# A change to a kernel

A Trainium2 kernel in Tile for eight cores. Each change is traced through the code before it is run; then its result is given, and at the end why.

## The inputs

From the reference program:

~~~python
kernel_name = 'mk_decoder_preln_d1_seqx_r4_0f9d7a'
~~~

The reference program's inputs, by name, type and shape, before any split over the cores:

~~~text
x: bfloat16 [8, 512, 256]
ctx_512: bfloat16 [8, 64, 128]
L0_attn_Wk: bfloat16 [256, 256]
L0_attn_Wr: bfloat16 [256, 256]
L0_attn_Wo: bfloat16 [256, 256]
L0_attn_time_decay: bfloat16 [256]
L0_attn_time_first: bfloat16 [256]
L0_xattn_Wq: bfloat16 [256, 256]
L0_xattn_bq: bfloat16 [256]
L0_xattn_Wk: bfloat16 [128, 256]
L0_xattn_bk: bfloat16 [256]
L0_xattn_Wv: bfloat16 [128, 256]
L0_xattn_bv: bfloat16 [256]
L0_xattn_Wo: bfloat16 [256, 256]
L0_xattn_bo: bfloat16 [256]
L0_ffn_phi_w: bfloat16 [2048, 256]
L0_ffn_phi_b: bfloat16 [2048]
L0_ffn_expert_w: bfloat16 [64, 256, 256]
L0_ffn_expert_b: bfloat16 [64, 256]
~~~

## The kernel

This version passes the check below. Parts that the changes do not touch are left out, as marked.

~~~python
import concourse.tile as tile
import concourse.bass as bass
from concourse import mybir
from concourse.libnrt import PhysicalAddress
from concourse.replica_groups import get_dma_mask_from_physical, logical_to_physical_core_id
BF = mybir.dt.bfloat16
F32 = mybir.dt.float32
I32 = mybir.dt.int32
A = mybir.AluOpType
F = mybir.ActivationFunctionType
AX = mybir.AxisListType
# ... lines 12 to 17 stand in the diff
        "x": (ALL8, None, None),
        "ctx_512": (ALL8, None, None),
        "L0_ffn_expert_w": (ALL8, None, None),
        "L0_ffn_expert_b": (ALL8, None),
    }
def kernel(tc, ins, outs):
# ... lines 24 to 38 left out
        self.key, self.reserve, self.ops, self.left, self.end, self.slot = key, reserve, 0, 0, 0.0, None
# ... lines 40 to 42 left out
class _Sched:
    def __init__(self, PS):
        self.PS, self.ops, self.wr, self.rd, self.nb = PS, [], {}, {}, 0
    def bank(self, reserve=0):
        self.nb += 1
        return _Bank(f"ps{self.nb}", reserve)
    def op(self, eng, cost, fn, r="", w="", ps=(), lat=0.0, at=0.0):
        o = _Op()
        o.eng, o.cost, o.fn, o.lat, o.at, o.ps, o.idx = eng, cost, fn, lat, at, ps, len(self.ops)
        deps = set()
        rk, wk = r.split(), w.split()
        for k in rk:
            assert k in self.wr, k
            deps.add(self.wr[k])
        for k in wk:
            if k in self.wr:
                deps.add(self.wr[k])
            deps.update(self.rd.get(k, ()))
        for k in rk:
            self.rd.setdefault(k, []).append(o)
        for k in wk:
            self.wr[k] = o
            self.rd[k] = []
        deps.discard(o)
        o.deps, o.r, o.w = deps, rk, wk
        for b in ps:
            b.left += 1
        self.ops.append(o)
# ... lines 71 to 78 stand in the diff
        for o in self.ops:
            for d in o.deps:
                succ[d].append(o)
        for o in reversed(self.ops):
            prio[o] = o.cost + o.lat + max([prio[x] + self.gap(o, x) for x in succ[o]], default=0.0)
        left = {o: len(o.deps) for o in self.ops}
        rdy = {o: o.at for o in self.ops}
        avail = [o for o in self.ops if not left[o]]
        free = {}
# ... lines 88 to 90 left out
        while avail:
# ... lines 92 to 94 left out
            for o in avail:
                t = max(free.get(o.eng, 0.0), rdy[o])
# ... lines 97 to 135 left out
    def f(self, b):
        if b.f32 is None:
            b.f32 = self.PS.tile([128, 512], F32, tag=f"bank{b.slot}", name=b.key, bufs=1)
        return b.f32
# ... lines 140 to 147 left out
class _Gather:
    def __init__(self, tc, dsts, mark_dst, mark_src):
# ... lines 150 to 152 left out
        self.cc = self.block.__enter__()
        self.cc.remote_dma_broadcast_einops(mark_dst[:], mark_src, remote_sem=self.cc.sems[-1], repeat="R p f -> S p R f")
        self.cc.wait_inc(self.cc.sems[-1], 16, acquire=[mark_dst[:]])
    def send(self, i, src):
        cc, dst, sem = self.cc, self.dsts[i], self.cc.sems[i]
        for arm in self.tc.SwitchCoreId([ET.Pool], n=128):
            rank = arm.logical % 8
            cc.remote_dma(dst[:, rank, :], src[:], remote_sem=sem, **_route(arm, 0))
            if rank == 0:
                phys = [logical_to_physical_core_id(arm.logical + r) for r in range(8)]
                cc.wait_inc(sem, sum(get_dma_mask_from_physical(a, phys[0]).bit_count() for a in phys), acquire=[dst[:]])
# ... lines 164 to 166 left out
def _fast(tc, nc, ins, out, C, PS, flag):
    v, s, g, te = nc.vector, nc.scalar, nc.gpsimd, nc.tensor
    S = _Sched(PS)
    f, hb, op = S.f, S.h, S.op
    n_t = [0]
    def sb(shape, dt, name=None):
# ... lines 173 to 180 stand in the diff
    ctx = sb([64, 128], BF, "ctx")
    Wkx, Wvx = sb([128, 256], BF, "Wkx"), sb([128, 256], BF, "Wvx")
    Wqx, Wox = sb([128, 2, 256], BF, "Wqx"), sb([128, 2, 256], BF, "Wox")
    phin = sb([128, 16, 256], BF, "phin")
    phs = sb([128, 2, 256], BF, "phs")
    rbv, rbo = sb([1, 256], BF, "rbv"), sb([1, 512], BF, "rbo")
    reb = sb([4, 2, 256], BF, "reb")
    We = sb([128, 8, 2, 256], BF, "We")
# ... lines 189 to 191 left out
    phv_in = wv2("L0_ffn_phi_w")
    bo1 = ins["L0_xattn_bo"][:].unsqueeze(0)
    def load(q, key, o, i, at):
        eng = {"SP": nc.sync, "S": s, "G": g}[q]
        op(q, 0.5, lambda: eng.dma_start(out=o, in_=i), w=key, lat=max(at - 1.0, 1.8), at=0.0)
    ident = sb([128, 128], BF, "ident")
    eps = sb([128, 2], F32, "eps")
    ones = sb([128, 128], BF, "ones")
    maskK = sb([128, 8], BF, "maskK")
    sel4 = sb([4, 4, 32], BF, "sel4")
    m32 = sb([128, 32], BF, "m32")
    z2x, z3x = sb([128, 4, 257], BF, "z2x"), sb([128, 4, 257], BF, "z3x")
    sa, sbb = sb([128, 2, 513], BF, "sa"), sb([128, 2, 513], BF, "sbb")
    fl = sb([128, NFL], F32, "fl")
    Vbd = sb([128, 8, 32], BF, "Vbd")
    fgs = [sb([128, 8, 256], BF, f"fg{i}") for i in range(4)]
    Xs = [sb([128, 8, 258], BF, f"Xs{h}") for h in range(2)]
    Xr = [sb([128, 8, 258], BF, f"Xr{h}") for h in range(2)]
    s.preload_act_table_set("natural_log_exp_and_others")
    g.memset(ident[:], 0.0)
    g.affine_select(out=ident[:], in_=ident[:], compare_op=A.not_equal, fill=1.0, base=0,
                    pattern=[[-1, 128]], channel_multiplier=1)
# ... lines 214 to 234 left out
    nc.sync.dma_start(out=reb[:], in_=ins["L0_ffn_expert_b"].rearrange("(h n) d -> n h d", h=2))
    nc.sync.dma_start(out=We[:], in_=ins["L0_ffn_expert_w"].rearrange("n (a p) h -> p n a h", p=128))
    pid = nc.sync.partition_id()
    nc.sync.dma_start(out=phs[:], in_=ins["L0_ffn_phi_w"][bass.ds(pid * 256, 256), :].rearrange("(a p) c -> p a c", p=128))
    for t, ks in ((2.5, "x0"), (3.4, "x1"), (2.6, "ident"), (3.1, "Wk"), (3.9, "Wr"), (6.6, "rows"), (4.0, "ctx"),
                  (4.5, "Wkx"), (5.0, "Wqx"), (5.4, "Wvx"), (7.4, "phin0"), (9.0, "phin1"), (9.4, "Wo"), (9.8, "Wox"),
                  (10.2, "rbv"), (10.8, "rbo"), (11.0, "reb"), (14.3, "We"), (18.0, "phs")):
        op("L" + ks, 0.0, lambda: None, w=ks, at=t)
    op("G", 2.6, lambda: None, at=2.0)
    def c0(fn, w, eng="V", cost=0.08):
        op(eng, cost, fn, w=w, at=0.3)
    c0(lambda: v.memset(eps[:, 0:1], 1e-5), "eps0")
    c0(lambda: v.memset(eps[:, 1:2], 0.25e-5), "eps1")
    c0(lambda: v.memset(ones[:], 1.0), "ones", cost=0.14)
    c0(lambda: v.memset(m32[:], 0.0), "m32")
    c0(lambda: v.memset(m32[0:64, 0:16], 1.0), "m32")
    c0(lambda: v.memset(m32[64:128, 16:32], 1.0), "m32")
    c0(lambda: v.memset(Vbd[:], 0.0), "Vbd", cost=0.14)
    op("G", 0.14, lambda: g.affine_select(out=maskK[:], in_=ones[:, 0:8], compare_op=A.is_ge, fill=0.0, base=0,
                                          pattern=[[-16, 8]], channel_multiplier=1), r="ones", w="maskK")
    op("G", 0.14, lambda: g.affine_select(out=maskK[:], in_=maskK[:], compare_op=A.is_ge, fill=0.0, base=15,
                                          pattern=[[16, 8]], channel_multiplier=-1), r="maskK", w="maskK")
    op("G", 0.26, lambda: g.affine_select(out=sel4[:], in_=ones[0:4, :].rearrange("p (a b) -> p a b", a=4),
                                          compare_op=A.is_equal, fill=0.0, base=0, pattern=[[-1, 4], [0, 32]],
                                          channel_multiplier=1), r="ones", w="sel4")
    op("G", 0.08, lambda: g.memset(z2x[:, :, 256:257], 1.0), w="z2one")
    op("G", 0.08, lambda: g.memset(z3x[:, :, 256:257], 1.0), w="z3one")
    op("G", 0.08, lambda: g.memset(sa[:, :, 0:1], 0.0), w="sa0c")
    op("G", 0.08, lambda: g.memset(sbb[:, :, 0:1], 0.0), w="sb0c")
    thr = sb([128, NFL], F32, "thr")
    for lo, hi, t in ((0, 2, 8000.0), (2, 4, 2.0 ** 60), (4, 6, 2.7), (6, 14, 1e16), (14, 15, 3.2), (15, 16, 64.0)):
        op("G", 0.08, lambda lo=lo, hi=hi, t=t: g.memset(thr[:, lo:hi], t), w=f"thr{lo}")
    for i in range(4):
        op("G", 1.1, lambda i=i: g.memset(fgs[i][:], 0.0), w=f"fg{i}", at=14.0)
    op("G", 0.08, lambda: g.memset(Xs[1][:, :, 256:258], 0.0), w="Xs1p")
    def layernorm(xin, xkey, ps, zx, zT, c, ext, zk, zone, zcost):
        st, mv, rs = sb([128, 2, 6], F32), sb([128, 2, 2], F32), sb([128, 2], F32)
        for j in range(2):
            op("V", 0.34, lambda j=j: v.bn_stats(out=st[:, j, :], in_=xin(j)), r=xkey, w=f"{zk}st{j}", ps=ps)
        for j in range(2):
            op("V", 0.08, lambda j=j: v.bn_aggr(out=mv[:, j, :], in_=st[:, j, :]), r=f"{zk}st{j}", w=f"{zk}mv{j}")
        op("S", 0.19, lambda: s.activation(out=rs[:], in_=mv[:, :, 1], func=F.Ln, bias=eps[:, 0:1], scale=1.0),
           r=f"{zk}mv0 {zk}mv1 eps0", w=f"{zk}ln")
        op("S", 0.1, lambda: s.activation(out=rs[:], in_=rs[:], func=F.Exp, scale=-0.5), r=f"{zk}ln", w=f"{zk}rs")
        p = S.bank()
        for j in range(2):
            i = 2 * c + j
            op("V", zcost, lambda j=j, i=i: v.tensor_scalar(out=zx[:, i, 0:256], in0=xin(j), scalar1=mv[:, j, 0:1],
                                                            scalar2=rs[:, j:j + 1], op0=A.subtract, op1=A.mult),
               r=f"{xkey} {zk}rs {zk}mv{j}", w=f"{zk}{i}", ps=ps)
            def tr(j=j, i=i):
                for a in range(2):
                    o = a * (128 + ext)
                    te.transpose(hb(p)[:, a * 256 + j * 128:a * 256 + (j + 1) * 128], zx[:, i, o:o + 128], ident[:])
            op("PE", 2 * TR, tr, r=f"{zk}{i} ident" + zone, w=f"{p.key}.{j}", ps=[p])
        op("S", 0.48, lambda: s.copy(out=zT[:, :, 256 * c:256 * c + 256],
                                     in_=hb(p)[:, 0:512].rearrange("p (a t) -> p a t", a=2)),
# ... lines 292 to 296 left out
    def transpose_w(n, key):
        p = S.bank()
        def tr():
            for a in range(2):
                for b in range(2):
                    te.transpose(hb(p)[:, (b * 2 + a) * 128:(b * 2 + a + 1) * 128], wkvW[:, n, a, b * 128:(b + 1) * 128],
                                 ident[:])
# ... lines 304 to 312 left out
    op("V", 0.09, lambda: v.tensor_copy(out=vec[:], in_=hb(pt)[:, 0:24]), r=pt.key, w="vec", ps=[pt])
    td, tf, bq, bk, phib = (vec[:, 0:2], vec[:, 2:4], vec[:, 4:6], vec[:, 6:8], vec[:, 8:24])
    dec = sb([128, 2], F32, "dec")
    op("S", 0.1, lambda: s.activation(out=dec[:], in_=td, func=F.Exp), r="vec", w="dec_")
    op("S", 0.1, lambda: s.activation(out=dec[:], in_=dec[:], func=F.Exp, scale=-1.0), r="dec_", w="dec")
    eu = fl[:, 4:6]
    op("S", 0.1, lambda: s.activation(out=eu, in_=tf, func=F.Exp), r="vec", w="eu")
    dg = sb([128, 2, 128], BF, "dg")
    for h in range(2):
        op("V", 0.16, lambda h=h: v.tensor_scalar(out=dg[:, h, :], in0=ident[:], scalar1=eu[:, h:h + 1], scalar2=2.7,
                                                  op0=A.mult, op1=A.min), r="eu ident", w=f"dg{h}")
# ... lines 324 to 327 left out
                                              accum_out=nck[:, a:a + 1]), r="Wk", w=f"nsq{a}")
    op("S", 0.1, lambda: s.activation(out=nck[:], in_=nck[:], func=F.Ln, bias=eps[:, 0:1], scale=256.0),
       r="nsq0 nsq1 eps0", w="nckl")
    op("S", 0.1, lambda: s.activation(out=nck[:], in_=nck[:], func=F.Exp, scale=0.5), r="nckl", w="ncke")
    op("V", 0.07, lambda: v.tensor_scalar(out=nck[:], in0=nck[:], scalar1=-1.0, scalar2=29.0, op0=A.mult, op1=A.add),
       r="ncke", w="nckm")
    op("V", 0.07, lambda: v.tensor_scalar(out=nck[:], in0=nck[:], scalar1=0.0, scalar2=None, op0=A.min), r="nckm", w="nck")
    outT = sb([128, 2, 512], BF, "outT")
    def wkv(c):
        ts_ = slice(256 * c, 256 * c + 256)
        nx = slice(256 * c + 1, 256 * c + 257)
        pr = [S.bank(), S.bank()]
        for n in range(2):
            def mm(n=n):
                for h in range(2):
                    for a in range(2):
                        te.matmul(f(pr[n])[:, h * 256:(h + 1) * 256], lhsT=wT[:, n, a, h * 128:(h + 1) * 128],
                                  rhs=z1T[:, a, ts_], start=a == 0, stop=a == 1)
            op("PE", 4 * MM(256), mm, r=f"wT{n} z1T{c}", w=pr[n].key, ps=[pr[n]])
        kp, rp = pr
        ek, vv, er, kv = (sb([128, 2, 256], BF) for _ in range(4))
        er1, den = sb([128, 512], BF), sb([128, 512], F32)
        for h in range(2):
            op("S", 0.36, lambda h=h: s.activation(out=ek[:, h, :], in_=f(kp)[:, h * 256:(h + 1) * 256], func=F.Exp,
                                                   bias=nck[:, h:h + 1], scale=1.0), r=f"{kp.key} nck", w=f"ek{c}{h}", ps=[kp])
        op("S", 0.48, lambda: s.copy(out=fv(vv), in_=f(rp)[:]), r=rp.key, w=f"vv{c}", ps=[rp])
        op("S", 0.57, lambda: s.activation(out=fv(er), in_=f(rp)[:], func=F.Exp, scale=-1.0, accum_out=fl[:, c:c + 1]),
           r=rp.key, w=f"er{c}", ps=[rp])
        op("V", 0.2, lambda: v.tensor_scalar(out=er1[:], in0=fv(er), scalar1=8100.0, scalar2=1.0, op0=A.min, op1=A.add),
           r=f"er{c}", w=f"er1{c}")
        lam = lambda h: dec[:, h:h + 1].to_broadcast([128, 256])
        ini = lambda t, h: 0.0 if c == 0 else t[:, h, 256 * c:256 * c + 1]
        for h in range(2):
            op("V", 0.62, lambda h=h: v.tensor_tensor_scan(out=sbb[:, h, nx], data0=lam(h), data1=ek[:, h, :],
                                                           initial=ini(sbb, h), op0=A.mult, op1=A.add),
               r=f"ek{c}{h} dec sb0c" + (f" sb{h}0" if c else ""), w=f"sb{h}{c}")
        for h in range(2):
            op("G", 0.58, lambda h=h: g.tensor_tensor(out=kv[:, h, :], in0=ek[:, h, :], in1=vv[:, h, :], op=A.mult),
               r=f"ek{c}{h} vv{c}", w=f"kv{c}{h}")
            op("V", 0.62, lambda h=h: v.tensor_tensor_scan(out=sa[:, h, nx], data0=lam(h), data1=kv[:, h, :],
                                                           initial=ini(sa, h), op0=A.mult, op1=A.add),
               r=f"kv{c}{h} dec sa0c" + (f" sa{h}0" if c else ""), w=f"sa{h}{c}")
        pd, pn = S.bank(), S.bank()
        for p, e, st, ek_, sk in ((pd, ek, sbb, "ek", "sb"), (pn, kv, sa, "kv", "sa")):
            for h in range(2):
                def mm(h=h, p=p, e=e, st=st):
                    o = f(p)[:, h * 256:(h + 1) * 256]
                    te.matmul(o, lhsT=dg[:, h, :], rhs=e[:, h, :], start=True, stop=False)
                    te.matmul(o, lhsT=ident[:], rhs=st[:, h, ts_], start=False, stop=True)
                op("PE", 2 * MM(256), mm, r=f"dg{h} ident {ek_}{c}{h} {sk}{h}{c} {sk}0c", w=f"{p.key}.{h}", ps=[p])
        op("V", 0.6, lambda: v.scalar_tensor_tensor(out=den[:], in0=f(pd)[:], scalar=1e-25, in1=er1[:], op0=A.max,
                                                        op1=A.mult),
           r=f"er1{c} {pd.key}.0 {pd.key}.1", w=f"den{c}", ps=[pd])
# ... lines 381 to 383 left out
        op("V", 0.6, lambda: v.tensor_tensor(out=outT[:, :, ts_], in0=f(pn)[:].rearrange("p (h t) -> p h t", h=2),
                                             in1=den[:].rearrange("p (h t) -> p h t", h=2), op=A.mult),
           r=f"rden{c} {pn.key}.0 {pn.key}.1", w=f"outT{c}", ps=[pn])
# ... lines 387 to 395 left out
    op("V", 0.13, lambda: v.tensor_copy(out=ctxT[:], in_=hb(pc_)[:, 0:64].unsqueeze(1).to_broadcast([128, 2, 64])),
       r=pc_.key, w="ctxT", ps=[pc_])
# ... lines 398 to 403 left out
        op("V", 0.19, lambda a=a: v.tensor_scalar(out=kT[:, a, :], in0=f(pk)[:, a * 64:(a + 1) * 64], scalar1=bk[:, a:a + 1],
                                                  scalar2=0.25, op0=A.add, op1=A.mult), r=f"{pk.key} vec", w=f"kT{a}", ps=[pk])
    op("V", 0.2, lambda: v.tensor_reduce(out=km[:], in_=kT[:], axis=AX.X, op=A.add), r="kT0 kT1", w="km_")
    op("V", 0.07, lambda: v.tensor_scalar(out=km[:], in0=km[:], scalar1=1.0 / 64, scalar2=None, op0=A.mult), r="km_", w="km")
    for a in range(2):
        op("V", 0.16, lambda a=a: v.tensor_scalar(out=kc[:, a, :], in0=kT[:, a, :], scalar1=km[:, a:a + 1], scalar2=None,
                                                  op0=A.subtract), r=f"kT{a} km", w=f"kc{a}")
        op("G", 1.0, lambda a=a: g.tensor_tensor(out=Kbd[:, a], in0=kc[:, a, :].unsqueeze(1).to_broadcast([128, 8, 64]),
                                                 in1=maskK[:].unsqueeze(2).to_broadcast([128, 8, 64]), op=A.mult),
           r=f"kc{a} maskK", w=f"Kbd{a}")
# ... lines 414 to 423 left out
        op("V", 0.06, lambda a=a, pa=pa: v.tensor_copy(out=wq0[:, a:a + 1], in_=pa()[:, 128:129]), r=pq.key, w=f"wq0{a}", ps=[pq])
        op("V", 0.19, lambda a=a, pa=pa: v.tensor_scalar(out=WqT[:, a, 0:128], in0=pa()[:, 0:128], scalar1=wq0[:, a:a + 1],
                                                         scalar2=None, op0=A.subtract), r=f"{pq.key} wq0{a}", w=f"WqTa{a}", ps=[pq])
        op("V", 0.19, lambda a=a, pa=pa: v.tensor_scalar(out=WqT[:, a, 128:255], in0=pa()[:, 129:256], scalar1=wq0[:, a:a + 1],
                                                         scalar2=None, op0=A.subtract), r=f"{pq.key} wq0{a}", w=f"WqTb{a}", ps=[pq])
        op("V", 0.06, lambda a=a: v.tensor_copy(out=WqT[:, a, 255:256], in_=bq[:, a:a + 1]), r="vec", w=f"WqTc{a}")
    Mq = sb([128, 2, 2, 512], BF, "Mq")
    for a in range(2):
        for b in range(2):
            pm = S.bank()
            op("PE", MM(512), lambda a=a, b=b, pm=pm: te.matmul(
                f(pm)[:], lhsT=WqT[:, a, b * 128:(b + 1) * 128], rhs=Kbd[:, a].rearrange("p h k -> p (h k)"), start=True, stop=True),
               r=f"WqTa{a} WqTb{a} WqTc{a} Kbd{a}", w=pm.key, ps=[pm])
            op("S", 0.48, lambda a=a, b=b, pm=pm: s.copy(out=Mq[:, b, a, :], in_=f(pm)[:]), r=pm.key, w=f"Mq{b}{a}", ps=[pm])
    pv = S.bank()
    def vmm():
        te.matmul(f(pv)[:, 0:256], lhsT=fv(ctxT), rhs=Wvx[:], start=True, stop=False)
        te.matmul(f(pv)[:, 0:256], lhsT=ones[0:1, 0:128], rhs=rbv[:], start=False, stop=True)
    op("PE", 2 * MM(256), vmm, r="ctxT Wvx ones rbv", w=pv.key, ps=[pv])
    for hh in range(2):
        q = slice(64 * hh, 64 * hh + 64)
        op("V", 0.2, lambda hh=hh, q=q: v.tensor_copy(
# ... lines 446 to 455 stand in the diff
        op("G", 0.95, lambda bs=bs: g.tensor_tensor(out=phe[:, bs, 0:256], in0=phin[:, bs, :],
                                                    in1=phin[:, bs, 128:129].to_broadcast([128, 2, 256]), op=A.subtract),
           r=f"phin{b // 4}", w=f"phe{b}")
    op("V", 0.08, lambda: v.tensor_copy(out=phe[:, :, 256], in_=phib), r="vec", w="pheb")
    phiT = sb([128, 2, 2048], BF, "phiT")
    for b in range(2):
        for a in range(2):
            p = S.bank()
            def tr(a=a, b=b, p=p):
                for j in range(8):
                    te.transpose(hb(p)[:, j * 128:(j + 1) * 128], phe[:, b * 8 + j, 129 * a:129 * a + 128], ident[:])
            op("PE", 8 * TR, tr, r=" ".join(f"phe{4 * b + k}" for k in range(4)) + " pheb ident", w=p.key, ps=[p])
            o = phiT[:, a, b * 1024:(b + 1) * 1024]
            if a:
                op("S", 0.9, lambda p=p, o=o: s.copy(out=o, in_=hb(p)[:]), r=p.key, w=f"phiT{a}{b}", ps=[p])
            else:
                op("V", 0.6, lambda p=p, o=o: v.tensor_copy(out=o, in_=hb(p)[:]), r=p.key, w=f"phiT{a}{b}", ps=[p])
    PHI = "phiT00 phiT01 phiT10 phiT11"
# ... lines 474 to 478 left out
    z2T, z3T = sb([128, 2, 512], BF, "z2T"), sb([128, 2, 512], BF, "z3T")
    catT = sb([128, 2, 512], BF, "catT")
    x3 = sb([128, 4, 256], F32, "x3")
    def resid(c, b, more):
        def mm():
            xb = f(b)
            te.matmul(xb[:], lhsT=ident[:], rhs=x[:, 2 * c:2 * c + 2, :].rearrange("p a b -> p (a b)"), start=True, stop=False)
            if more:
                te.matmul(xb[:], lhsT=ones[0:1, 0:128], rhs=rbo[:], start=False, stop=False)
            for j in range(2):
                for a in range(2):
                    te.matmul(xb[:, j * 256:(j + 1) * 256], lhsT=outT[:, a, (2 * c + j) * 128:(2 * c + j + 1) * 128],
                              rhs=wT[:, 2, a, :], start=False, stop=not more and j == 1 and a == 1)
        op("PE", (2 if more else 1) * MM(512) + 4 * MM(256), mm, r=f"x{c} outT{c} wT2 ident ones rbo", w=b.key, ps=[b])
    def stage_b(c):
        ts_ = slice(256 * c, 256 * c + 256)
        xb = S.bank()
        resid(c, xb, False)
        layernorm(lambda j: f(xb)[:, j * 256:(j + 1) * 256], xb.key, [xb], z2x, z2T, c, 1, "z2", " z2one", 0.45)
        x3b = S.bank()
        pc, pd = S.bank(), S.bank()
        for a in range(2):
            for jj in range(2):
                st = S.bank()
                def smm(a=a, jj=jj, st=st):
                    for j2 in range(2):
                        j = jj * 2 + j2
                        for b in range(2):
                            te.matmul(f(st)[:, j2 * 256:(j2 + 1) * 256], lhsT=Mq[:, b, a, j * 128:(j + 1) * 128],
                                      rhs=z2T[:, b, ts_], start=b == 0, stop=b == 1)
                op("PE", 4 * MM(256), smm, r=f"Mq0{a} Mq1{a} z2T{c}", w=st.key, ps=[st])
                P = sb([128, 2, 256], BF)
                fi = 6 + c * 4 + a * 2 + jj
                k = f"P{c}{a}{jj}"
                op("S", 0.57, lambda st=st, P=P, fi=fi: s.activation(out=fv(P), in_=f(st)[:], func=F.Exp, accum_out=fl[:, fi:fi + 1]),
                   r=st.key, w=k, ps=[st])
                def amm(a=a, jj=jj, P=P):
                    for j2 in range(2):
                        j = jj * 2 + j2
                        q = slice(32 * j, 32 * j + 32)
                        te.matmul(f(pd)[q, a * 256:(a + 1) * 256], lhsT=m32[:], rhs=P[:, j2, :], start=True, stop=True,
                                  tile_position=(0, 32 * j))
                        te.matmul(f(pc)[q, a * 256:(a + 1) * 256], lhsT=Vbd[:, a * 4 + j, :], rhs=P[:, j2, :], start=True,
                                  stop=True, tile_position=(0, 32 * j))
                op("PE", 4 * MM(256), amm, r=f"{k} m32 Vbd0 Vbd1", w=f"{pd.key}.{a}{jj} {pc.key}.{a}{jj}", ps=[pd, pc])
        resid(c, x3b, True)
        lr = sb([128, 512], F32)
        al = lambda b: " ".join(f"{b.key}.{a}{j}" for a in range(2) for j in range(2))
        op("V", 0.6, lambda: v.tensor_scalar(out=lr[:], in0=f(pd)[:], scalar1=1e18, scalar2=None, op0=A.min), r=al(pd),
           w=f"cl{c}", ps=[pd])
        op("S", 0.52, lambda: s.activation(out=lr[:], in_=lr[:], func=F.Ln), r=f"cl{c}", w=f"lnd{c}")
        op("S", 0.52, lambda: s.activation(out=lr[:], in_=lr[:], func=F.Exp, scale=-1.0), r=f"lnd{c}", w=f"lr{c}")
        op("V", 0.6, lambda: v.tensor_tensor(out=catT[:, :, ts_], in0=f(pc)[:].rearrange("p (a t) -> p a t", a=2),
                                             in1=lr[:].rearrange("p (a t) -> p a t", a=2), op=A.mult),
# ... lines 533 to 545 left out
    op("V", 0.09, lambda: v.tensor_tensor(out=okc[:], in0=fl[:], in1=thr[:], op=A.is_le),
       r="er0 er1 rden0 rden1 eu fl14 fl15 thr0 thr2 thr4 thr6 thr14 thr15 "
         + " ".join(f"P{c}{a}{j}" for c in range(2) for a in range(2) for j in range(2)), w="okc")
    op("V", 0.09, lambda: v.tensor_reduce(out=okr[:], in_=okc[:], axis=AX.X, op=A.add), r="okc", w="okr")
    op("V", 0.09, lambda: v.tensor_copy(out=Xs[0][:, :, 256:258], in_=okr[:].unsqueeze(2).to_broadcast([128, 8, 2])), r="okr",
       w="Xs0p")
    phv = phiT[:].rearrange("p a (c h e) -> p a h c e", c=8, h=2)
    Ys = [sb([128, 256], BF, f"Ys{h}") for h in range(2)]
    Yg = [sb([128, 8, 256], BF, f"Yg{h}") for h in range(2)]
    Ds, Es, xts = {}, {}, {}
    def lg(i, h):
        E = Es[i, h] = sb([128, 8, 32, 4], BF)
        for c in range(2):
            p = S.bank()
            def mm(c=c, p=p):
                for a in range(2):
                    te.matmul(f(p)[:], lhsT=z3T[:, a, i * 128:(i + 1) * 128], rhs=phv[:, a, h, 4 * c:4 * c + 4, :],
                              start=a == 0, stop=a == 1)
            op("PE", 2 * MM(512), mm, r=f"z3T{i // 2} {PHI}", w=p.key, ps=[p])
            op("S", 0.48, lambda c=c, p=p: s.activation(out=E[:, 4 * c:4 * c + 4].rearrange("q c p n -> q c n p"),
                                                        in_=f(p)[:].rearrange("q (c n p) -> q c n p", c=4, n=4), func=F.Exp),
               r=p.key, w=f"E{i}{h}{c}", ps=[p])
    def dsp(i, h, pool):
        k = f"{i}{h}"
        E = Es[i, h]
        Ef = E[:].rearrange("q c p n -> q c (p n)")
        L, L2 = sb([128, 8, 64], BF), sb([128, 8, 32], BF)
        e, eng, m = ("G", g, 3.2) if pool else ("V", v, 1.0)
        op(e, 0.335 * m, lambda: eng.tensor_tensor(out=L[:], in0=Ef[:, :, 0:64], in1=Ef[:, :, 64:128], op=A.add),
           r=f"E{k}0 E{k}1", w=f"L{k}")
        op(e, 0.2 * m, lambda: eng.tensor_tensor(out=L2[:], in0=L[:, :, 0:32], in1=L[:, :, 32:64], op=A.add),
           r=f"L{k}", w=f"L2{k}")
        dn, rdn = sb([128, 8, 4], F32), sb([128, 8, 4], BF)
# ... lines 579 to 586 stand in the diff
        for i in range(4):
# ... lines 588 to 594 stand in the diff
            o = Xs[h][:, 2 * q:2 * q + 2, 0:256]
            pp = lambda q=q: f(bk_[q])[:].rearrange("q (c d) -> q c d", c=2)
            if q % 2:
                op("V", 0.6, lambda o=o, pp=pp: v.tensor_copy(out=o, in_=pp()), r=bk_[q].key, w=f"Xs{h}{q}", ps=[bk_[q]])
            else:
                op("S", 0.48, lambda o=o, pp=pp: s.copy(out=o, in_=pp()), r=bk_[q].key, w=f"Xs{h}{q}", ps=[bk_[q]])
        def send():
            with tc.collective(replica_groups=GROUPS, shared_outs=[Xr[h][:]], sems=1) as cc:
# ... lines 603 to 638 stand in the diff
            for r in range(8):
                te.matmul(f(pr)[:, 0:256], lhsT=ident[:], rhs=Xr[h][:, r, 0:256], start=r == 0, stop=r == 7)
        op("PE", 8 * MM(256), rsum, r=f"Xr{h} ident", w=pr.key, ps=[pr])
        X, st, mv, rs = sb([128, 256], F32), sb([128, 6], F32), sb([128, 2], F32), sb([128, 2], F32)
        k = f"e{h}"
        op("V", 0.33, lambda: v.tensor_scalar(out=X[:], in0=f(pr)[:, 0:256], scalar1=65000.0, scalar2=-33000.0, op0=A.min, op1=A.max),
           r=pr.key, w=k + "X", ps=[pr])
        op("V", 0.34, lambda: v.bn_stats(out=st[:], in_=X[:]), r=k + "X", w=k + "st")
        op("V", 0.08, lambda: v.bn_aggr(out=mv[:], in_=st[:]), r=k + "st", w=k + "mv")
        op("S", 0.19, lambda: s.activation(out=rs[:, 0:1], in_=mv[:, 1:2], func=F.Ln, bias=eps[:, 1:2], scale=0.25),
           r=k + "mv eps1", w=k + "ln")
        op("S", 0.1, lambda: s.activation(out=rs[:, 0:1], in_=rs[:, 0:1], func=F.Exp, scale=-0.5), r=k + "ln", w=k + "rs")
        op("V", 0.13, lambda: v.tensor_scalar(out=rs[:, 1:2], in0=mv[:, 0:1], scalar1=rs[:, 0:1], scalar2=-1.0, op0=A.mult,
                                              op1=A.mult), r=k + "rs " + k + "mv", w=k + "nb")
        op("S", 0.5, lambda: s.activation(out=X[:], in_=X[:], func=F.Exp, bias=rs[:, 1:2], scale=rs[:, 0:1]),
           r=k + "nb " + k + "rs " + k + "X", w=k + "x1")
        op("S", 0.31, lambda: s.activation(out=X[:], in_=X[:], func=F.Ln, bias=1.0, scale=1.0), r=k + "x1", w=k + "x2")
        op("S", 0.31, lambda: s.activation(out=X[:], in_=X[:], func=F.Exp, scale=-1.0), r=k + "x2", w=k + "x3")
        T = sb([128, 256], BF)
        op("V", 0.2, lambda: v.tensor_scalar(out=T[:], in0=X[:], scalar1=-2.0, scalar2=1.0, op0=A.mult, op1=A.add),
           r=k + "x3", w=k + "T")
        pT, py = S.bank(), S.bank()
        def ttr():
            for a in range(2):
                te.transpose(hb(pT)[:, a * 128:(a + 1) * 128], T[:, a * 128:(a + 1) * 128], ident[:])
        op("PE", 2 * TR, ttr, r=k + "T ident", w=pT.key, ps=[pT])
        TT = sb([128, 2, 128], BF)
        op("V", 0.2, lambda: v.tensor_copy(out=fv(TT), in_=hb(pT)[:, 0:256]), r=pT.key, w=k + "TT", ps=[pT])
        Tv = TT[:].rearrange("d a (p n) -> d a n p", n=4)
        def emm():
            te.matmul(f(py)[:, 0:256], lhsT=fv(sel4), rhs=reb[:, h, :], start=True, stop=False)
            for n in range(4):
                for a in range(2):
                    te.matmul(f(py)[32 * n:32 * n + 32, 0:256], lhsT=Tv[:, a, n, :], rhs=We[:, h * 4 + n, a, :], start=False,
                              stop=a == 1, tile_position=(0, 32 * n))
        op("PE", 9 * MM(256), emm, r=k + "TT sel4 reb We", w=py.key, ps=[py])
        op("V", 0.33, lambda: v.tensor_copy(out=Ys[h][:], in_=f(py)[:, 0:256]), r=py.key, w=f"Ys{h}", ps=[py])
        def send():
            with tc.collective(replica_groups=GROUPS, shared_outs=[Yg[h][:]], sems=1) as cc:
# ... lines 678 to 684 stand in the diff
        op("PE", 0.03, lambda: te.matmul(f(p)[0:1, 0:8], lhsT=ones[:, 0:1], rhs=Xr[0][:, :, 256], start=True, stop=True),
           r="Xr0 ones", w=p.key, ps=[p])
        op("V", 0.08, lambda: v.tensor_reduce(out=tot[:], in_=f(p)[0:1, 0:8], axis=AX.X, op=A.add), r=p.key, w="tot", ps=[p])
        op("V", 0.08, lambda: v.tensor_scalar(out=flag[:], in0=tot[:], scalar1=8 * 128 * NFL - 0.5, scalar2=None, op0=A.is_lt),
           r="tot", w="flag")
    for i, h in ((0, 0), (1, 0), (0, 1), (1, 1)):
        lg(i, h)
        dsp(i, h, True)
    for i, h in ((2, 0), (3, 0)):
        lg(i, h)
        dsp(i, h, False)
    xtilde(0)
    for i, h in ((2, 1), (3, 1)):
# ... lines 698 to 705 stand in the diff
    gat, mark = [], sb([16, 8, 16], BF, "mark")
    op("G", 0.6, lambda: gat.append(_Gather(tc, fgs, mark, ident[0:16, 0:16])), r="Yg0 Yg1 fg0 fg1 fg2 fg3", w="gather")
    for i in range(4):
        c = i // 2
        b = S.bank(2)
        tk = slice(i * 128, (i + 1) * 128)
        for h in range(2):
            def pf(h=h, b=b, i=i, c=c):
# ... lines 714 to 720 stand in the diff
        op("G", 0.3, lambda i=i, fin=fin: gat[0].send(i, fin), r=f"fin{i} fg{i} gather", w=f"fg{i} gather", lat=2.3)
        op("SP", 0.6, lambda i=i, fg=fg: nc.sync.dma_start(out=out.rearrange("b (i p) d -> i p b d", p=128)[i], in_=fg[:]),
           r=f"fg{i}", w=f"out{i}", lat=4.0)
    with tc.manual_schedule(engines={ET.PE, ET.Activation, ET.DVE, ET.Pool, ET.SP}):
        S.run()
def _safe(tc, nc, ins, out, C, W, PS):
    v, s, g, te = nc.vector, nc.scalar, nc.gpsimd, nc.tensor
    def mm(name="mm"):
        return PS.tile([128, 512], F32, tag="mm", name=name, bufs=4)
    def big(name="big"):
        return PS.tile([128, 1024], F32, tag="big", name=name, bufs=2)
    def tps(name="tps"):
        return PS.tile([128, 1024], BF, tag="mm", name=name, bufs=4)
# ... lines 734 to 736 left out
    for n, key in enumerate(("L0_attn_Wk", "L0_attn_Wr", "L0_attn_Wo")):
# ... lines 738 to 758 left out
    phin = C.tile([128, 16, 256], BF, name="phin")
# ... lines 760 to 762 left out
    reb = C.tile([1, 8, 256], BF, name="reb")
    nc.sync.dma_start(out=reb[:], in_=ins["L0_ffn_expert_b"][:, :].unsqueeze(0))
    We = C.tile([128, 8, 2, 256], BF, name="We")
    nc.sync.dma_start(out=We[:], in_=ins["L0_ffn_expert_w"].rearrange("n (a p) h -> p n a h", p=128))
    ident = C.tile([128, 128], BF, name="ident")
    g.memset(ident[:], 0.0)
    g.affine_select(out=ident[:], in_=ident[:], compare_op=A.not_equal, fill=1.0, base=0,
                    pattern=[[-1, 128]], channel_multiplier=1)
    eps = C.tile([128, 1], F32, name="eps")
    v.memset(eps[:], 1e-5)
    ones = C.tile([128, 512], BF, name="ones")
# ... lines 774 to 777 left out
    g.affine_select(out=maskK[:], in_=ones[:, 0:8], compare_op=A.is_ge, fill=0.0, base=0,
                    pattern=[[-16, 8]], channel_multiplier=1)
    g.affine_select(out=maskK[:], in_=maskK[:], compare_op=A.is_ge, fill=0.0, base=15,
                    pattern=[[16, 8]], channel_multiplier=-1)
    maskV = C.tile([128, 4, 128], BF, name="maskV")
    for hh in range(2):
        q = slice(64 * hh, 64 * hh + 64)
        g.affine_select(out=maskV[q], in_=ones[q].rearrange("p (a b) -> p a b", a=4), compare_op=A.is_ge,
                        fill=0.0, base=-16 * hh, pattern=[[-32, 4], [1, 128]], channel_multiplier=0)
        g.affine_select(out=maskV[q], in_=maskV[q], compare_op=A.is_ge,
                        fill=0.0, base=15 + 16 * hh, pattern=[[32, 4], [-1, 128]], channel_multiplier=0)
    selH = C.tile([16, 16, 64], BF, name="selH")
    g.memset(selH[:], 0.0)
    g.affine_select(out=selH[:], in_=selH[:], compare_op=A.not_equal, fill=1.0, base=0,
                    pattern=[[-1, 16], [0, 64]], channel_multiplier=1)
# ... lines 793 to 831 left out
    for h in range(2):
# ... lines 833 to 840 left out
        s.copy(out=k[:], in_=kps[:])
        vv = W.tile([128, 512], BF, tag="vv", name="vv")
        s.copy(out=vv[:], in_=rps[:])
        er = W.tile([128, 512], F32, tag="f1_", name="er")
# ... lines 845 to 860 left out
        sb = W.tile([128, 513], BF, tag="sb", name="sb")
# ... lines 862 to 875 left out
        den = W.tile([128, 512], BF, tag="den", name="den")
        t1 = W.tile([128, 512], BF, tag="t1", name="t1")
# ... lines 878 to 922 left out
    z3T = C.tile([128, 2, 512], BF, name="z3T")
    qT = C.tile([128, 2, 512], BF, name="qT")
    catT = C.tile([128, 2, 512], BF, name="catT")
    for gi in range(2):
# ... lines 927 to 952 left out
        for a in range(2):
            pc = mm("pcat")
            P = W.tile([128, 4, 256], BF, tag="f0", name="P")
# ... lines 956 to 983 left out
    Xs = [C.tile([128, 8, 2, 128], BF, name=f"Xs{h}") for h in range(2)]
    Xr = [C.tile([128, 8, 256], BF, name=f"Xr{h}") for h in range(2)]
    Ys = [C.tile([128, 256], BF, name=f"Ys{h}") for h in range(2)]
    Yg = [C.tile([128, 8, 256], BF, name=f"Yg{h}") for h in range(2)]
    phv = phiT[:].rearrange("p a (c h e) -> p a h c e", c=8, h=2)
    rbv2 = rphib[:].rearrange("p (c h e) -> p h c e", c=8, h=2)
    D = C.tile([128, 4, 2, 8, 128], BF, name="D")
    CT = C.tile([128, 16, 512], BF, name="CT")
# ... lines 992 to 1008 left out
        v.reciprocal(out=mD[:], in_=mD[:])
# ... lines 1010 to 1017 left out
        v.reciprocal(out=mC[:], in_=mC[:])
# ... lines 1019 to 1026 left out
    for h in range(2):
# ... lines 1028 to 1036 left out
        with tc.collective(replica_groups=GROUPS, shared_outs=[Xr[h][:]], sems=1) as cc:
            (r,) = cc.sems
            cc.remote_dma_broadcast_einops(Xr[h][:], Xs[h][:].rearrange("p r a e -> p r (a e)"), remote_sem=r,
                                           rearrange="R p S f -> S p R f")
            cc.wait_inc(r, 16, acquire=[Xr[h][:]])
    for h in range(2):
# ... lines 1043 to 1045 left out
        X = W.tile([128, 2, 128], BF, tag="X", name="X")
# ... lines 1047 to 1062 left out
        T = W.tile([128, 2, 128], BF, tag="T", name="T")
# ... lines 1064 to 1067 left out
        py = mm("py")
        Tv = T[:].rearrange("d a (p n) -> d a n p", n=4)
# ... lines 1070 to 1075 left out
        with tc.collective(replica_groups=GROUPS, shared_outs=[Yg[h][:]], sems=1) as cc:
            (r,) = cc.sems
            cc.remote_dma_broadcast_einops(Yg[h][:], Ys[h][:], remote_sem=r, repeat="R p f -> S p R f")
            cc.wait_inc(r, 16, acquire=[Yg[h][:]])
    for i in range(4):
        pf = mm("pf")
# ... lines 1082 to 1085 left out
        fg = C.tile([128, 8, 256], BF, name=f"fg{i}")
        with tc.collective(replica_groups=GROUPS, shared_outs=[fg[:]], sems=1) as cc:
            (r,) = cc.sems
            cc.remote_dma_broadcast_einops(fg[:], fin[:], remote_sem=r, repeat="R p f -> S p R f")
            cc.wait_inc(r, 16, acquire=[fg[:]])
        nc.sync.dma_start(out=out.rearrange("b (i p) d -> i p b d", p=128)[i], in_=fg[:])
~~~

## The check

Each version is built for the chip and then run in the instruction-level simulator with its race detector on. The run must end, and the outputs must be finite and agree with the reference within bounds. A version can fail by a data race, a semaphore race, a deadlock, NaN or inf, wrong values, a read of memory that it has not written, or a refusal by the build. The simulator fills memory that was never written with NaN and refuses most reads of bytes that still belong to an earlier tile. Tile gives a tile its slot at its first write; tiles of one tag take their slots in the order in which the code first writes them, while other ready work may be reordered; a deadlock over slots is found when the kernel is built. The race detector takes semaphore waits and drains, with what follows from them, as order. Queue order serves between TensorE's matmuls and transposes, except in the row-tile case below; on another engine it does not order a compute instruction's write after an earlier compute instruction's read, whatever the distance. It also counts as data races, when nothing orders them, two engines on one PSUM bank and 32-partition quadrant, reads included; two matmuls from different row tiles of one tiling mode into one bank and quadrant; and two Pool instructions in which different Q7 cores both read or both write the same 16 partitions, the cores being counted from each operand's start partition. A wait on an engine's compute instruction covers its earlier compute instructions. Most reads of SBUF or PSUM bytes last written under another tensor's name are refused, padding included.

## Change 1, to the kernel above

~~~diff
--- before.py
+++ after.py
@@ -12,6 +12,8 @@
 ET = mybir.EngineType
 GROUPS = [list(range(8))]
 NFL = 16
+CT_ON_V = ()
+C_POOL = ()
 ALL8 = ("core_a", "core_b", "hbm")
 def input_shard_spec():
     return {
@@ -71,8 +73,10 @@
     @staticmethod
     def gap(a, b):
         if a.eng == b.eng:
-            return {"PE": 0.0, "V": 0.06, "S": 0.1, "G": 0.1}.get(a.eng, 0.0)
-        return 0.16
+            return {"PE": 0.0, "V": 0.12, "S": 0.13, "G": 0.1}.get(a.eng, 0.0)
+        if a.eng == "PE":
+            return 0.19
+        return {"PE": 0.17, "S": 0.14, "V": 0.1 if a.eng == "G" else 0.14}.get(b.eng, 0.13)
     def run(self, nbanks=8):
         prio = {}
         succ = {o: [] for o in self.ops}
@@ -173,8 +177,8 @@
         n_t[0] += 1
         return C.tile(shape, dt, name=name or f"t{n_t[0]}")
     fv = lambda t: t[:].rearrange("p a b -> p (a b)")
-    MM = lambda n: 0.01 + n * 0.00052
-    TR = 0.075
+    MM = lambda n: n * 0.00047
+    TR = 0.06
     x = sb([128, 4, 256], BF, "x")
     wkvW = sb([128, 3, 2, 256], BF, "wkvW")
     rows = sb([24, 128], BF, "rows")
@@ -446,10 +450,6 @@
             out=Vbd[q, :, 16 * hh:16 * hh + 16],
             in_=f(pv)[q, 0:256].rearrange("p (j e) -> p j e", e=32)[:, :, 16 * hh:16 * hh + 16]),
            r=f"{pv.key} Vbd", w=f"Vbd{hh}", ps=[pv])
-    s32 = sb([128, 4, 32], BF, "s32")
-    op("V", 0.2, lambda: v.tensor_reduce(out=s32[:, 0, :], in_=ident[:].rearrange("p (a b) -> p b a", b=32), axis=AX.X, op=A.add),
-       r="ident", w="s32a")
-    op("V", 0.12, lambda: v.tensor_copy(out=s32[:, 1:4, :], in_=s32[:, 0:1, :].to_broadcast([128, 3, 32])), r="s32a", w="s32")
     phe = sb([128, 16, 257], BF, "phe")
     for b in range(8):
         bs = slice(2 * b, 2 * b + 2)
@@ -579,8 +579,11 @@
         op("V", 0.335, lambda: v.tensor_reduce(out=dn[:], in_=L2[:].rearrange("q c (p n) -> q c n p", n=4), axis=AX.X, op=A.add),
            r=f"L2{k}", w=f"dn{k}")
         op("V", 0.27, lambda: v.reciprocal(out=rdn[:], in_=dn[:]), r=f"dn{k}", w=f"rdn{k}")
-        D = Ds[i, h] = E
-        op("V", 0.6, lambda: v.tensor_tensor(out=D[:], in0=E[:], in1=rdn[:].unsqueeze(2).to_broadcast([128, 8, 32, 4]), op=A.mult),
+        D = Ds[i, h] = (phin[:, 4 * i:4 * i + 4, :] if h == 0 else phe[:, 4 * i:4 * i + 4, 0:256]).rearrange(
+            "q a (b p n) -> q a b p n", b=2, n=4)
+        op("V", 0.6, lambda: v.tensor_tensor(
+            out=D, in0=E[:].rearrange("q (a b) p n -> q a b p n", b=2),
+            in1=rdn[:].rearrange("q (a b) n -> q a b n", b=2).unsqueeze(3).to_broadcast([128, 4, 2, 32, 4]), op=A.mult),
            r=f"rdn{k} E{k}0 E{k}1", w=f"D{k}")
     def xtilde(h):
         bk_ = [S.bank(2) for _ in range(4)]
@@ -588,7 +591,7 @@
             def mm(i=i):
                 for c in range(8):
                     te.matmul(f(bk_[c // 2])[:, (c % 2) * 256:(c % 2 + 1) * 256],
-                              lhsT=Ds[i, h][:, c].rearrange("q p n -> q (p n)"), rhs=z3x[:, i, 0:256],
+                              lhsT=Ds[i, h][:, c // 2, c % 2].rearrange("q p n -> q (p n)"), rhs=z3x[:, i, 0:256],
                               start=i == 0 and c % 2 == 0, stop=i == 3 and c % 2 == 1)
             op("PE", 8 * MM(256), mm, r=f"D{i}{h} z3{i}", w=" ".join(b.key for b in bk_), ps=bk_)
         for q in range(4):
@@ -603,36 +606,41 @@
                 (r,) = cc.sems
                 cc.remote_dma_broadcast_einops(Xr[h][:], Xs[h][:], remote_sem=r, rearrange="R p S f -> S p R f")
                 cc.wait_inc(r, 16, acquire=[Xr[h][:]])
-        op("G", 0.3, send, r=f"Xs{h}p " + " ".join(f"Xs{h}{q}" for q in range(4)), w=f"Xr{h}", lat=2.3)
+        op("G", 0.3, send, r=f"Xs{h}p " + " ".join(f"Xs{h}{q}" for q in range(4)), w=f"Xr{h}", lat=2.6)
     CT = [sb([128, 16, 256], BF, f"CT{c}") for c in range(2)]
-    def combine_weights(c, eng, nn):
-        for j0 in range(0, 16, 2):
+    def combine_weights(i, pool):
+        E0, E1 = Es[i, 0], Es[i, 1]
+        e, eng, m = ("G", g, 3.3) if pool else ("V", v, 1.0)
+        t1, t2, t3 = sb([128, 512], BF), sb([128, 256], BF), sb([128, 128], BF)
+        B0, B1 = (X[:].rearrange("q c p n -> q (c p n)") for X in (E0, E1))
+        ek_ = " ".join(f"E{i}{h}{c}" for h in range(2) for c in range(2))
+        op(e, 0.335 * m, lambda: eng.tensor_tensor(out=t1[:], in0=B0[:, 0:512], in1=B0[:, 512:1024], op=A.add), r=ek_, w=f"ca{i}")
+        t1b = sb([128, 512], BF)
+        op(e, 0.335 * m, lambda: eng.tensor_tensor(out=t1b[:], in0=B1[:, 0:512], in1=B1[:, 512:1024], op=A.add), r=ek_, w=f"cb{i}")
+        op(e, 0.335 * m, lambda: eng.tensor_tensor(out=t1[:], in0=t1[:], in1=t1b[:], op=A.add), r=f"ca{i} cb{i}", w=f"cc{i}")
+        op("V", 0.2, lambda: v.tensor_tensor(out=t2[:], in0=t1[:, 0:256], in1=t1[:, 256:512], op=A.add), r=f"cc{i}", w=f"cd{i}")
+        op("V", 0.13, lambda: v.tensor_tensor(out=t3[:], in0=t2[:, 0:128], in1=t2[:, 128:256], op=A.add), r=f"cd{i}", w=f"ce{i}")
+        dc, rx = sb([128, 32], F32), sb([128, 128], BF)
+        op("V", 0.2, lambda: v.tensor_reduce(out=dc[:], in_=t3[:].rearrange("q (p n) -> q p n", n=4), axis=AX.X, op=A.add),
+           r=f"ce{i}", w=f"cf{i}")
+        op("V", 0.27, lambda: v.reciprocal(out=dc[:], in_=dc[:]), r=f"cf{i}", w=f"cg{i}")
+        op("V", 0.15, lambda: v.tensor_copy(out=rx[:].rearrange("q (p n) -> q p n", n=4),
+                                            in_=dc[:].unsqueeze(2).to_broadcast([128, 32, 4])), r=f"cg{i}", w=f"rx{i}")
+        for h in range(2):
+            E = Es[i, h][:].rearrange("q c p n -> q c (p n)")
+            op("V", 0.6, lambda E=E: v.tensor_tensor(out=E, in0=E, in1=rx[:].unsqueeze(1).to_broadcast([128, 8, 128]), op=A.mult),
+               r=f"rx{i}", w=f"E{i}{h}0 E{i}{h}1")
             p = S.bank()
-            def mm(j0=j0, p=p):
-                for j in (j0, j0 + 1):
-                    for a in range(2):
-                        te.matmul(f(p)[:, (j - j0) * 256:(j - j0 + 1) * 256], lhsT=phv[:, a, j // 8, j % 8, :],
-                                  rhs=z3T[:, a, c * 256:(c + 1) * 256], start=a == 0, stop=a == 1)
-            op("PE", 4 * MM(256), mm, r=f"z3T{c} {PHI}", w=p.key, ps=[p])
-            op("S", 0.48, lambda j0=j0, p=p: s.activation(out=CT[c][:, j0:j0 + 2, :].rearrange("p a b -> p (a b)"), in_=f(p)[:],
-                                                          func=F.Exp), r=p.key, w=f"CE{c}{j0}", ps=[p])
-        p = S.bank()
-        def den():
-            for j in range(16):
-                te.matmul(f(p)[:, 0:256], lhsT=fv(s32), rhs=CT[c][:, j, :], start=j == 0, stop=j == 15)
-        op("PE", 16 * MM(256), den, r="s32 " + " ".join(f"CE{c}{j}" for j in range(0, 16, 2)), w=p.key, ps=[p])
-        lc, rc = sb([128, 256], F32), sb([128, 256], BF)
-        op("V", 0.33, lambda: v.tensor_scalar(out=lc[:], in0=f(p)[:, 0:256], scalar1=1e18, scalar2=None, op0=A.min),
-           r=p.key, w=f"cc{c}", ps=[p])
-        op("S", 0.31, lambda: s.activation(out=lc[:], in_=lc[:], func=F.Ln), r=f"cc{c}", w=f"lc{c}")
-        op("S", 0.31, lambda: s.activation(out=rc[:], in_=lc[:], func=F.Exp, scale=-1.0), r=f"lc{c}", w=f"rc{c}")
-        for j in range(0, 16, nn):
-            o = CT[c][:, j:j + nn, :]
-            e, en = ("G", g) if eng == "G" else ("V", v)
-            op(e, 0.56 * nn if eng == "G" else 0.07 + 0.134 * nn,
-               lambda o=o, en=en: en.tensor_tensor(out=o, in0=o, in1=rc[:].unsqueeze(1).to_broadcast([128, nn, 256]), op=A.mult),
-               r=f"rc{c} " + " ".join(f"CE{c}{jj}" for jj in range(j, j + nn, 2)),
-               w=" ".join(f"CN{c}{jj}" for jj in range(j, j + nn)))
+            def tr(h=h, p=p):
+                for c in range(8):
+                    te.transpose(hb(p)[:, c * 128:(c + 1) * 128], Es[i, h][:, c].rearrange("q p n -> q n p"), ident[:])
+            op("PE", 8 * TR, tr, r=f"E{i}{h}0 E{i}{h}1 ident", w=p.key, ps=[p])
+            o = CT[i // 2][:, 8 * h:8 * h + 8, (i % 2) * 128:(i % 2) * 128 + 128]
+            pin = lambda p=p: hb(p)[:].rearrange("q (c t) -> q c t", c=8)
+            if (i, h) in CT_ON_V:
+                op("V", 0.6, lambda o=o, pin=pin: v.tensor_copy(out=o, in_=pin()), r=p.key, w=f"CT{i}{h}", ps=[p])
+            else:
+                op("S", 0.9, lambda o=o, pin=pin: s.copy(out=o, in_=pin()), r=p.key, w=f"CT{i}{h}", ps=[p])
     def experts(h):
         pr = S.bank()
         def rsum():
@@ -678,7 +686,7 @@
                 (r,) = cc.sems
                 cc.remote_dma_broadcast_einops(Yg[h][:], Ys[h][:], remote_sem=r, repeat="R p f -> S p R f")
                 cc.wait_inc(r, 16, acquire=[Yg[h][:]])
-        op("G", 0.3, send, r=f"Ys{h}", w=f"Yg{h}", lat=2.3)
+        op("G", 0.3, send, r=f"Ys{h}", w=f"Yg{h}", lat=2.6)
     def decide():
         p = S.bank()
         tot = sb([1, 1], F32)
@@ -698,8 +706,8 @@
         lg(i, h)
         dsp(i, h, False)
     xtilde(1)
-    combine_weights(0, "V", 4)
-    combine_weights(1, "V", 4)
+    for i in range(4):
+        combine_weights(i, i in C_POOL)
     experts(0)
     experts(1)
     decide()
@@ -714,7 +722,7 @@
                 for r in range(8):
                     te.matmul(f(b)[:, 0:256], lhsT=CT[c][:, h * 8 + r, (i % 2) * 128:(i % 2 + 1) * 128], rhs=Yg[h][:, r, :],
                               start=h == 0 and r == 0, stop=h == 1 and r == 7)
-            op("PE", 8 * MM(256), pf, r=(f"{b.key} " if h else "") + f"Yg{h} " + " ".join(f"CN{c}{h * 8 + r}" for r in range(8)), w=b.key, ps=[b])
+            op("PE", 8 * MM(256), pf, r=(f"{b.key} " if h else "") + f"Yg{h} CT{i}{h}", w=b.key, ps=[b])
         fin, fg = sb([128, 256], BF), fgs[i]
         op("V", 0.33, lambda b=b, fin=fin, i=i: v.tensor_tensor(out=fin[:], in0=f(b)[:, 0:256], in1=x3[:, i, :], op=A.add),
            r=f"{b.key} x3{c}", w=f"fin{i}", ps=[b])
~~~

### Trace

1. The diff, in its order.
   - Constants `CT_ON_V = ()` and `C_POOL = ()` are added.
   - `gap` and the costs `MM`, `TR` change. These feed only the scheduler.
   - Tile `s32` and its two V ops go.
   - `dsp`: `D` moves from `E` in place to views of `phin` (h = 0) and `phe` (h = 1).
   - `xtilde`: the lhsT index becomes `[:, c // 2, c % 2]`.
   - The two collective sends get `lat=2.6`.
   - `combine_weights(c, eng, nn)` becomes `combine_weights(i, pool)`: six new tiles per call, in-place scaling of `E`, PE transposes, a copy into `CT`.
   - Four calls replace two, and `pf` reads key `CT{i}{h}`.

2. Order and costs. `gap`, `MM`, `TR` and `lat` enter `prio` and the simulated times. `deps` comes from keys alone, so a new order still respects the keys. One bank is taken per `S.bank()`, and `op` counts its uses in `left`. The bank-picking lines are left out.

3. `D` over `phin`: does a D write meet a pending read of `phin`? For i = 0, h = 0 the bytes are `phin[:, 0:4, :]`; for i = 3, `phin[:, 12:16, :]`. The printed readers of `phin` are the G subtractions, which write `phe0..7`. `D{k}` needs `E{k}0 E{k}1`, whose matmuls read `PHI`, all four phiT blocks, whose transposes read every `phe` key. All phin reads therefore precede any D write. This closes by the chain.

4. `D` over `phe`: `phe[:, 4i:4i+4, 0:256]` has row stride 257. Its readers are the transposes, with columns `129a:129a+128`, all before PHI. Column 256 is not written. Each D is fully written before `xtilde` reads it, through key `D{i}{h}`. The shape is 256 = 2 × 32 × 4, so c = 5 maps to a = 2, b = 1, element 128, which is right. Closed.

5. Is the D operand legal? As written it has free dims 4, 2, 32, 4. `E` collapses to one run, the phe view to (257,4),(1,256), and `rdn` to (4,8),(0,32),(1,4). Each fits three free dims if merged separately. Whether the builder merges them is not printed; this remains a small risk.

6. Is `E` overwritten too early? The scaling op has `w=E{i}{h}0 E{i}{h}1`. `op` adds the earlier readers as dependences: the `L` adds, the D multiply and `ca`, `cb`. The transposes then read the new keys. Closed.

7. Does the softmax denominator match? Old `s32` had a one where k % 32 = m, so it summed over n (e = 32n + p), c and h for each p. New: `t1` adds c halves and then both h, `t2` and `t3` bring 512 down to 128 = (p n), and `dc` reduces over n. `rx` repeats each of the 32 values four times, in the `[c, p, n]` layout of `E`. The group is the same. The bf16 sums add rounding below a percent. `dc` is F32, so the reduced sum is stored in full precision.

8. Transpose: `Es[i, h][:, c].rearrange("q p n -> q n p")` gives rows e = 32n + p, the order `CT` had and the order of the expert output at partitions `32n`. The input is three-dimensional with element step 4. Eight outputs of 128 bf16 fill 1024 × 2 = 2048 bytes, one bank. The copy lands in `CT[i // 2][:, 8h:8h+8, (i%2)*128 : +128]`; `pf` reads row `h*8 + r` in those columns. For i = 3, h = 1: `CT[1]`, rows 8..15, columns 128..255. Agrees.

9. Space. Removed: `s32` 256 bytes, and `lc` 1024 plus `rc` 512, twice: 3328 in all. Added per i: `t1` 1024, `t1b` 1024, `t2` 512, `t3` 256, `dc` 128, `rx` 256 = 3200; four times is 12800. Net growth is 9472 bytes per partition. `sb` gives each tile its own name in pool `C`, so nothing is shared. How close was the pool?

10. Printed tiles of `_fast` after the change, bytes per partition:
    - `x` to `We`: 2048 + 3072 + 256 + 256 + 1024 + 2048 + 8192 + 1024 + 1536 + 1024 + 8192 = 28672.
    - `ident`, `eps`, `ones`, `maskK`, `sel4`, `m32`, about 860; `z2x`, `z3x` 4112; `sa`, `sbb` 4104; `fl`, `thr`, `Vbd` 640; `fgs` 16384; `Xs`, `Xr` 16512. Running: about 71300.
    - Layernorm statistics about 500; `dg` 512; `outT` 2048; wkv 7168 × 2 = 14336; `Mq` 4096. About 92800.
    - `phe` 8224, `phiT` 8192, `z2T`, `z3T`, `catT` 6144, `x3` 4096; stage_b (4 × 1024 + 2048) × 2 = 12288. About 131700.
    - `Ys` 1024, `Yg` 8192, `E` 8 × 2048 = 16384, dsp 1728 × 8 = 13824, `CT` 16384. About 187500.
    - Experts about 4200, `fin` 2048, `mark` 256, new combine tiles 12800. About 206800.

11. Some tiles are declared in lines left out, yet printed indexing fixes their sizes: `wT[:, n, a, 256]` with n to 2 is 3072, `z1T` 2048, `Kbd` 2 × 8 × 64 bf16 2048, `WqT` 1024, `kT`, `kc`, `ctxT` at least 256 each. That is 8960, for about 215760. The Trainium skill's SBUF page gives 224 KiB less 16 KiB of descriptor scratch, about 208 KiB. The sum is over by about 2.7 KiB, before the first layernorm's `zx` (about 2 KiB more) or anything in another pool.

12. Cross-check against the passing version: 215760 − 9472 = 206288, which fits with at most about 6,500 bytes spare. The growth of 9472 exceeds that. `D` costs nothing new, since it lies in `phin` and `phe`; `E` existed before. The sum would fit only if several left-out tiles were views of printed ones; nothing printed says so.

13. Weighing. The aliasing of `D`, the in-place scaling of `E` and the index maps all close. The operand dims of steps 5 and 8 are possible build refusals. The space total is the firm finding: the printed and implied tiles exceed the usable partition, met at build time on every schedule. The forecast is a refusal for lack of SBUF space, with some doubt from the unseen declarations.

Verdict before the run: the build refuses it (chance of passing: 27 in 100).

### Result

The version was refused by the build.

~~~text
AssertionError: matmul: the stationary operand (lhsT) lowers to [[1024, 128], [1, 4], [4, 32]], which must be a [K, M] pattern with exactly one free dimension (got 3 dims including the partition dim); slice or rearrange lhsT so its free dims merge (the compiler back end: "RHS AP can only have one free dimension")
~~~

## Why change 1 failed

Another version passed the same check. Against the failing version (the hunks that bear on the fault; 5 others are left out):

~~~diff
--- before.py
+++ after.py
@@ -202,7 +202,8 @@
     eps = sb([128, 2], F32, "eps")
     ones = sb([128, 128], BF, "ones")
     maskK = sb([128, 8], BF, "maskK")
-    sel4 = sb([4, 4, 32], BF, "sel4")
+    sel4 = sb([4, 32, 4], BF, "sel4")
+    TTs = [sb([128, 2, 512], BF, f"TT{h}") for h in range(2)]
     m32 = sb([128, 32], BF, "m32")
     z2x, z3x = sb([128, 4, 257], BF, "z2x"), sb([128, 4, 257], BF, "z3x")
     sa, sbb = sb([128, 2, 513], BF, "sa"), sb([128, 2, 513], BF, "sbb")
@@ -258,8 +259,8 @@
                                           pattern=[[-16, 8]], channel_multiplier=1), r="ones", w="maskK")
     op("G", 0.14, lambda: g.affine_select(out=maskK[:], in_=maskK[:], compare_op=A.is_ge, fill=0.0, base=15,
                                           pattern=[[16, 8]], channel_multiplier=-1), r="maskK", w="maskK")
-    op("G", 0.26, lambda: g.affine_select(out=sel4[:], in_=ones[0:4, :].rearrange("p (a b) -> p a b", a=4),
-                                          compare_op=A.is_equal, fill=0.0, base=0, pattern=[[-1, 4], [0, 32]],
+    op("G", 0.26, lambda: g.affine_select(out=sel4[:], in_=ones[0:4, :].rearrange("p (a b) -> p a b", b=4),
+                                          compare_op=A.is_equal, fill=0.0, base=0, pattern=[[0, 32], [-1, 4]],
                                           channel_multiplier=1), r="ones", w="sel4")
     op("G", 0.08, lambda: g.memset(z2x[:, :, 256:257], 1.0), w="z2one")
     op("G", 0.08, lambda: g.memset(z3x[:, :, 256:257], 1.0), w="z3one")
@@ -269,7 +270,9 @@
     for lo, hi, t in ((0, 2, 8000.0), (2, 4, 2.0 ** 60), (4, 6, 2.7), (6, 14, 1e16), (14, 15, 3.2), (15, 16, 64.0)):
         op("G", 0.08, lambda lo=lo, hi=hi, t=t: g.memset(thr[:, lo:hi], t), w=f"thr{lo}")
     for i in range(4):
-        op("G", 1.1, lambda i=i: g.memset(fgs[i][:], 0.0), w=f"fg{i}", at=14.0)
+        op("G", 1.74, lambda i=i: g.memset(fgs[i][:], 0.0), w=f"fg{i}", at=20.0)
+    for h in range(2):
+        op("G", 0.9, lambda h=h: g.memset(TTs[h][:], 0.0), w=f"TTz{h}", at=20.0)
     op("G", 0.08, lambda: g.memset(Xs[1][:, :, 256:258], 0.0), w="Xs1p")
     def layernorm(xin, xkey, ps, zx, zT, c, ext, zk, zone, zcost):
         st, mv, rs = sb([128, 2, 6], F32), sb([128, 2, 2], F32), sb([128, 2], F32)
@@ -633,7 +639,7 @@
             p = S.bank()
             def tr(h=h, p=p):
                 for c in range(8):
-                    te.transpose(hb(p)[:, c * 128:(c + 1) * 128], Es[i, h][:, c].rearrange("q p n -> q n p"), ident[:])
+                    te.transpose(hb(p)[:, c * 128:(c + 1) * 128], Es[i, h][:, c].rearrange("q p n -> q (p n)"), ident[:])
             op("PE", 8 * TR, tr, r=f"E{i}{h}0 E{i}{h}1 ident", w=p.key, ps=[p])
             o = CT[i // 2][:, 8 * h:8 * h + 8, (i % 2) * 128:(i % 2) * 128 + 128]
             pin = lambda p=p: hb(p)[:].rearrange("q (c t) -> q c t", c=8)
@@ -670,15 +676,17 @@
             for a in range(2):
                 te.transpose(hb(pT)[:, a * 128:(a + 1) * 128], T[:, a * 128:(a + 1) * 128], ident[:])
         op("PE", 2 * TR, ttr, r=k + "T ident", w=pT.key, ps=[pT])
-        TT = sb([128, 2, 128], BF)
-        op("V", 0.2, lambda: v.tensor_copy(out=fv(TT), in_=hb(pT)[:, 0:256]), r=pT.key, w=k + "TT", ps=[pT])
-        Tv = TT[:].rearrange("d a (p n) -> d a n p", n=4)
+        TT = TTs[h]
+        dst = TT[:].rearrange("d a f -> d (a f)")
+        dst = bass.AP(tensor=dst.tensor, offset=dst.offset, ap=[list(dst.ap[0]), [512, 2], [129, 4], [4, 32]])
+        op("V", 0.25, lambda: v.tensor_copy(out=dst, in_=hb(pT)[:, 0:256].rearrange("d (a p n) -> d a n p", a=2, n=4)),
+           r=f"{pT.key} TTz{h}", w=k + "TT", ps=[pT])
         def emm():
-            te.matmul(f(py)[:, 0:256], lhsT=fv(sel4), rhs=reb[:, h, :], start=True, stop=False)
+            te.matmul(f(py)[:, 0:256], lhsT=sel4[:].rearrange("k p n -> k (p n)"), rhs=reb[:, h, :], start=True, stop=False)
             for n in range(4):
                 for a in range(2):
-                    te.matmul(f(py)[32 * n:32 * n + 32, 0:256], lhsT=Tv[:, a, n, :], rhs=We[:, h * 4 + n, a, :], start=False,
-                              stop=a == 1, tile_position=(0, 32 * n))
+                    te.matmul(f(py)[:, 0:256], lhsT=TT[:, a, n * 128:(n + 1) * 128], rhs=We[:, h * 4 + n, a, :], start=False,
+                              stop=n == 3 and a == 1)
         op("PE", 9 * MM(256), emm, r=k + "TT sel4 reb We", w=py.key, ps=[py])
         op("V", 0.33, lambda: v.tensor_copy(out=Ys[h][:], in_=f(py)[:, 0:256]), r=py.key, w=f"Ys{h}", ps=[py])
         def send():
~~~

The message comes from the transpose in `combine_weights`: `te.transpose(..., Es[i, h][:, c].rearrange("q p n -> q n p"), ident[:])`. `E` is `[128, 8, 32, 4]`, so a partition row is 1024 elements. One `c` holds p with step 4 and n with step 1. Swapping them gives `[1024, 128], [1, 4], [4, 32]`, the printed pattern. Two dims merge only if the outer step equals the inner step times the inner count; here the outer step is 1 and the inner dim spans 4 × 32 = 128, so the two free dims cannot merge. The transposed data is the stationary operand, and the rule, from the message, is a `[K, M]` pattern with exactly one free dimension.

The passing kernel's reordered lhsT, `Tv[:, a, n, :]`, fixed n and left one dim of 32 with step 4, which is legal.

The repair writes `"q p n -> q (p n)"`, one run of 128. That alone would change the `CT` row order from 32n + p to 4p + n. So `sel4` becomes `[4, 32, 4]` with pattern `[[0, 32], [-1, 4]]`. `TTs`, zeroed first, receives value (n, p) at 129n + 4p: column 4p + n of block n. The expert matmuls then write all 128 rows in the new order. This cures the fault and keeps the contraction consistent.

On a chip. The build refuses this version, so no program exists and nothing reaches a chip.

The trace in hindsight. The outcome was reached by a wrong cause: step 13 rested on "The space total is the firm finding", but the build stopped at the transpose's lhsT. Step 8 had the deciding line, saw that the input "is three-dimensional with element step 4", and closed with "Agrees" on indices, never testing the stationary operand's free dims; step 13 kept it only as "possible". The sums recount correctly: 3328, 12800, 9472, 28672, 8960, 215760 against about 208 KiB. Steps 11 and 12 leaned on left-out declarations, and whether the failing version also exceeds the space was not run. The passing version builds, so it lacks that fault, although its shown hunks add 3072 bytes (two `TTs` of 2048 in place of two `TT` of 512). Unless a left-out hunk frees about 5.7 KiB, the total or the limit of step 11 is wrong. Step 5's doubt is only partly answered: by the keys, the scaling of an `E` waits for the D multiply that reads it, so at least one D multiply came before the refused transpose and the build did not stop at it; the repair's `dsp` lines are not shown.

To carry over. When a change feeds a rearranged view to a TensorE transpose or as lhsT, write out its [step, count] pairs and check that the free dims merge into one, before checking that the indices agree.
